# A change to a kernel

A Trainium2 kernel in Tile for eight cores. Each change is traced through the code before it is run; then its result is given, and at the end why.

## The inputs

From the reference program:

~~~python
kernel_name = 'mk_audio_tower_d1_tok_audfeat512_r4_da5b27'
~~~

The reference program's inputs, by name, type and shape, before any split over the cores:

~~~text
x: bfloat16 [32, 750, 128]
L0_tok_W: bfloat16 [2048, 128]
L0_tok_b: bfloat16 [128]
L0_tok_gamma: bfloat16 [128]
L0_tok_beta: bfloat16 [128]
L0_attn_gamma: bfloat16 [128]
L0_attn_w_qkv: bfloat16 [128, 1536]
L0_attn_b_qkv: bfloat16 [1536]
L0_attn_w_a: bfloat16 [128, 512]
L0_attn_b_a: bfloat16 [512]
L0_attn_w_out: bfloat16 [512, 128]
L0_attn_b_out: bfloat16 [128]
L0_ffn_router_w: bfloat16 [16, 128]
L0_ffn_router_b: bfloat16 [16]
L0_ffn_w1: bfloat16 [16, 512, 128]
L0_ffn_b1: bfloat16 [16, 512]
L0_ffn_w2: bfloat16 [16, 128, 512]
L0_ffn_b2: bfloat16 [16, 128]
~~~

## The kernel

This version passes the check below.

~~~python
from concourse import mybir
import concourse.bass as bass
BF = mybir.dt.bfloat16
F32 = mybir.dt.float32
U32 = mybir.dt.uint32
ACT = mybir.ActivationFunctionType
OP = mybir.AluOpType
AX = mybir.AxisListType
B, N, D, H, E, FF = 4, 92, 128, 8, 16, 512
T = B * N
TT = [(0, 128), (128, 128), (256, 112)]
EPS = 1e-5
def input_shard_spec():
    return {"x": (("core_a", "core_b", "hbm"), None, None)}
def kernel(tc, ins, outs):
    nc = tc.nc
    out = outs[0]
    pe, dve, act, pool, sp = nc.tensor, nc.vector, nc.scalar, nc.gpsimd, nc.sync
    with tc.sbuf_pool(name="sb", bufs=1) as sb, tc.psum_pool(name="ps", bufs=1) as ps:
        x = ins["x"][:].flatten_outer_dims()
        x_row = [0, 750, 1500, 2248]
        x_off = [0, 0, 0, 2]
        xT = [sb.tile([128, 1, 752], BF, name=f"xT{b}") for b in range(B)]
        w_tok = [sb.tile([128, 4, D], BF, name=f"wtok{i}") for i in range(4)]
        w_src = ins["L0_tok_W"][:].rearrange("(t d) e -> d t e", d=128)
        vec = sb.tile([82, 128], BF, name="vec")
        wa = sb.tile([128, 512], BF, name="wa")
        wqkv = sb.tile([128, 1536], BF, name="wqkv")
        wout = sb.tile([128, 4, 128], BF, name="wout")
        rwT = sb.tile([128, 1, 16], BF, name="rwT")
        w1T = sb.tile([128, 1, E * FF], BF, name="w1T")
        w2T = sb.tile([128, 4, E * D], BF, name="w2T")
        gam = sb.tile([128, 128], BF, name="gam")
        bet = sb.tile([128, 128], BF, name="bet")
        bout = sb.tile([128, 128], BF, name="bout")
        rb = sb.tile([128, E], BF, name="rb")
        bv = sb.tile([1, 512], BF, name="bv")
        b2 = sb.tile([E, 128], BF, name="b2")
        for i in range(4):
            sp.dma_start_transpose(out=xT[i][:], in_=x[x_row[i]:x_row[i] + 752, :])
            act.dma_start(out=w_tok[i][:], in_=w_src[:, 4 * i:4 * i + 4, :])
        bqkv = ins["L0_attn_b_qkv"]
        act.dma_start(out=vec[0:1, :], in_=ins["L0_tok_b"][:].rearrange("(r p) -> r p", p=128))
        act.dma_start(out=vec[1:2, :], in_=ins["L0_attn_gamma"][:].rearrange("(r p) -> r p", p=128))
        act.dma_start(out=vec[2:10, :], in_=bqkv[0:1024].rearrange("(r p) -> r p", p=128))
        act.dma_start(out=vec[10:14, :], in_=ins["L0_attn_b_a"][:].rearrange("(r p) -> r p", p=128))
        act.dma_start(out=vec[14:78, :], in_=ins["L0_ffn_b1"][:].rearrange("e (c p) -> (e c) p", p=128))
        def bcast(name):
            return ins[name][:].rearrange("(o e) -> o e", o=1).broadcast_to([128, ins[name].shape[0]])
        pool.dma_start(out=gam[:], in_=bcast("L0_tok_gamma"))
        pool.dma_start(out=bet[:], in_=bcast("L0_tok_beta"))
        sp.dma_start(out=wa[:], in_=ins["L0_attn_w_a"][:])
        sp.dma_start(out=wqkv[:], in_=ins["L0_attn_w_qkv"][:])
        pool.dma_start(out=bv[:], in_=bqkv[1024:1536].rearrange("(o e) -> o e", o=1))
        pool.dma_start(out=bout[:], in_=bcast("L0_attn_b_out"))
        pool.dma_start(out=rb[:], in_=bcast("L0_ffn_router_b"))
        pool.dma_start(out=b2[:], in_=ins["L0_ffn_b2"][:])
        sp.dma_start(out=wout[:], in_=ins["L0_attn_w_out"][:].rearrange("(c p) e -> p c e", p=128))
        sp.dma_start_transpose(out=rwT[:], in_=ins["L0_ffn_router_w"][:])
        sp.dma_start_transpose(out=w1T[:], in_=ins["L0_ffn_w1"][:].flatten_outer_dims())
        sp.dma_start_transpose(out=w2T[:], in_=ins["L0_ffn_w2"][:].flatten_outer_dims())
        ident = sb.tile([128, 128], BF, name="ident")
        ones = sb.tile([1, 128], BF, name="ones")
        mask = sb.tile([N, N], F32, name="mask")
        iota = sb.tile([128, E], F32, name="iota")
        half = sb.tile([128, N], F32, name="half")
        pool.memset(ident[:], 0.0)
        pool.affine_select(out=ident[:], in_=ident[:], compare_op=OP.not_equal, fill=1.0, base=0,
                           pattern=[[-1, 128]], channel_multiplier=1)
        pool.memset(mask[:], 0.125)
        pool.affine_select(out=mask[:], in_=mask[:], compare_op=OP.is_ge, fill=0.0, base=0,
                           pattern=[[1, N]], channel_multiplier=-1)
        pool.iota(iota[:], pattern=[[1, E]], base=0, channel_multiplier=0, allow_small_or_imprecise_dtypes=True)
        pool.memset(ones[:], 1.0)
        pool.memset(half[:], 0.5)
        mhalf = sb.tile([128, 3], F32, name="mhalf")
        pool.memset(mhalf[:], -0.5)
        cols = sb.tile([128, 82], F32, name="cols")
        v_ps = ps.tile([128, 128], BF, tag="tr", bufs=2, name="v_ps")
        pe.transpose(v_ps[:, 0:78], vec[0:78, :], ident[0:78, 0:78])
        dve.tensor_copy(cols[:, 0:78], v_ps[:, 0:78])
        ba_half = sb.tile([128, 4], F32, name="ba_half")
        dve.tensor_scalar(ba_half[:], cols[:, 10:14], 0.5, None, op0=OP.mult)
        def big(name):
            return ps.tile([128, 512], F32, tag="big", bufs=4, name=name)
        hT = sb.tile([128, T], BF, name="hT")
        for b in range(B):
            p = big("tok")
            for t in range(16):
                o = x_off[b] + t
                rhs = xT[b][:, 0, o:o + 8 * (N - 1) + 1:8]
                pe.matmul(p[:, 0:N], lhsT=w_tok[t // 4][:, t % 4, :], rhs=rhs, start=(t == 0), stop=(t == 15))
            act.activation(hT[:, b * N:(b + 1) * N], p[:, 0:N], ACT.Gelu, bias=cols[:, 0:1])
        mv1 = sb.tile([128, 3, 2], F32, name="mv1")
        mv2 = sb.tile([128, 3, 2], F32, name="mv2")
        sc = sb.tile([128, 3, 4], F32, name="sc")
        h = sb.tile([128, 3, 128], F32, name="h")
        hn = sb.tile([128, 3, 128], F32, name="hn")
        hb = sb.tile([128, 3, 128], F32, name="hb")
        xn = sb.tile([128, 3, 128], BF, name="xn")
        xnT = sb.tile([128, T], BF, name="xnT")
        def stats(mv, src, i, m):
            st = sb.tile([128, 6], F32, tag="st", bufs=3, name="st")
            dve.bn_stats(st[0:m, :], src)
            dve.bn_aggr(mv[0:m, i, :], st[0:m, :])
        def rsqrt(dst, src, k, op, m):
            pool.tensor_scalar(dst, src, k, None, op0=op)
            pool.tensor_tensor(dst, dst, mhalf[0:m, 0:1], op=OP.pow)
        for i, (o, m) in enumerate(TT):
            tp = ps.tile([128, 128], BF, tag="tr", bufs=2, name="tp")
            pe.transpose(tp[0:m, :], hT[:, o:o + m], ident[:])
            stats(mv1, tp[0:m, :], i, m)
            rsqrt(sc[0:m, i, 0:1], mv1[0:m, i, 1:2], EPS, OP.add, m)
            dve.tensor_scalar(hn[0:m, i, :], tp[0:m, :], mv1[0:m, i, 0:1], sc[0:m, i, 0:1],
                              op0=OP.subtract, op1=OP.mult)
            dve.tensor_tensor(hn[0:m, i, :], hn[0:m, i, :], gam[0:m, :], op=OP.mult)
            dve.tensor_tensor(h[0:m, i, :], hn[0:m, i, :], bet[0:m, :], op=OP.add)
            pool.tensor_tensor(hb[0:m, i, :], h[0:m, i, :], bout[0:m, :], op=OP.add)
            stats(mv2, h[0:m, i, :], i, m)
            s = sc[0:m, i, :]
            rsqrt(s[:, 0:1], mv2[0:m, i, 1:2], EPS, OP.add, m)
            dve.scalar_tensor_tensor(s[:, 1:2], mv2[0:m, i, 1:2], s[:, 0:1], s[:, 0:1], op0=OP.mult, op1=OP.mult)
            rsqrt(s[:, 2:3], s[:, 1:2], 1e-24 / 128.0, OP.max, m)
            dve.tensor_tensor(s[:, 3:4], s[:, 2:3], s[:, 0:1], op=OP.mult)
            dve.tensor_scalar(xn[0:m, i, :], h[0:m, i, :], mv2[0:m, i, 0:1], s[:, 3:4],
                              op0=OP.subtract, op1=OP.mult)
            tq = ps.tile([128, 128], BF, tag="tr", bufs=2, name="tq")
            pe.transpose(tq[:, 0:m], xn[0:m, i, :], ident[0:m, 0:m])
            act.activation(xnT[:, o:o + m], tq[:, 0:m], ACT.Copy, scale=cols[:, 1:2])
        v = sb.tile([N, B, 512], BF, name="v")
        for b in range(B):
            p = big("v")
            pe.matmul(p[0:N, :], lhsT=xnT[:, b * N:(b + 1) * N], rhs=wqkv[:, 1024:1536], start=True, stop=False)
            pe.matmul(p[0:N, :], lhsT=ones[:, 0:N], rhs=bv[:], start=False, stop=True)
            act.activation(v[:, b, :], p[0:N, :], ACT.Copy)
        oT = sb.tile([128, 4, T], BF, name="oT")
        for c in range(4):
            cs = slice(c * 128, (c + 1) * 128)
            pa = big("pa")
            pe.matmul(pa[:, 0:T], lhsT=wa[:, cs], rhs=xnT[:], start=True, stop=True)
            u = sb.tile([128, T], F32, tag="u", bufs=2, name="u")
            act.activation(u[:], pa[:, 0:T], ACT.Tanh, bias=ba_half[:, c:c + 1], scale=0.5)
            dve.tensor_scalar(u[:], u[:], 1.0, 2e-10, op0=OP.add, op1=OP.max)
            A = sb.tile([128, T], F32, tag="A", bufs=2, name="A")
            for b in range(B):
                bs = slice(b * N, (b + 1) * N)
                dve.tensor_tensor_scan(A[:, bs], u[:, bs], half[:], 1.0, op0=OP.mult, op1=OP.mult)
            Ac = sb.tile([128, T], F32, tag="Ac", bufs=2, name="Ac")
            dve.tensor_scalar(Ac[:], A[:], 1e-8, None, op0=OP.max)
            dve.reciprocal(Ac[:], Ac[:])
            pq = big("pq")
            pe.matmul(pq[:, 0:T], lhsT=wqkv[:, c * 128:(c + 1) * 128], rhs=xnT[:], start=True, stop=True)
            qs = sb.tile([128, T], BF, tag="qs", bufs=2, name="qs")
            dve.scalar_tensor_tensor(qs[:], pq[:, 0:T], cols[:, 2 + c:3 + c], A[:], op0=OP.add, op1=OP.mult)
            pk = big("pk")
            pe.matmul(pk[:, 0:T], lhsT=wqkv[:, 512 + c * 128:512 + (c + 1) * 128], rhs=xnT[:], start=True, stop=True)
            ks = sb.tile([128, T], BF, tag="ks", bufs=2, name="ks")
            dve.scalar_tensor_tensor(ks[:], pk[:, 0:T], cols[:, 6 + c:7 + c], Ac[:], op0=OP.add, op1=OP.mult)
            at = []
            for hh in range(2):
                r = slice(hh * 64, (hh + 1) * 64)
                sp_ = big("sim")
                for b in range(B):
                    bs = slice(b * N, (b + 1) * N)
                    pe.matmul(sp_[0:N, bs], lhsT=ks[r, bs], rhs=qs[r, bs], start=True, stop=True)
                a_ = sb.tile([N, B, N], BF, tag="attn", bufs=4, name="attn")
                dve.tensor_tensor(a_[:], sp_[0:N, 0:T].rearrange("p (b n) -> p b n", b=B),
                                  mask[:].rearrange("p (o n) -> p o n", o=1).broadcast_to([N, B, N]), op=OP.mult)
                at.append(a_)
            po = ps.tile([128, 512], F32, tag="y", bufs=2, name="po")
            for hh in range(2):
                hd = 2 * c + hh
                for b in range(B):
                    pe.matmul(po[hh * 64:(hh + 1) * 64, b * N:(b + 1) * N], lhsT=v[:, b, hd * 64:(hd + 1) * 64],
                              rhs=at[hh][:, b, :], start=True, stop=True)
            act.activation(oT[:, c, :], po[:, 0:T], ACT.Copy)
        h2 = sb.tile([128, 3, 128], F32, name="h2")
        acc = sb.tile([128, 3, 128], F32, name="acc")
        xt = sb.tile([128, 3, 128], BF, name="xt")
        xtT = sb.tile([128, T], BF, name="xtT")
        mv3 = sb.tile([128, 3, 2], F32, name="mv3")
        rs3 = sb.tile([128, 3, 1], F32, name="rs3")
        g = sb.tile([128, 3, E], F32, name="g")
        for i, (o, m) in enumerate(TT):
            p = ps.tile([128, 512], F32, tag="y", bufs=2, name="proj")
            for c in range(4):
                pe.matmul(p[0:m, 0:128], lhsT=oT[:, c, o:o + m], rhs=wout[:, c, :], start=(c == 0), stop=(c == 3))
            dve.tensor_tensor(h2[0:m, i, :], p[0:m, 0:128], hb[0:m, i, :], op=OP.add)
            stats(mv3, h2[0:m, i, :], i, m)
            rsqrt(rs3[0:m, i, :], mv3[0:m, i, 1:2], EPS, OP.add, m)
            dve.tensor_scalar(xt[0:m, i, :], h2[0:m, i, :], mv3[0:m, i, 0:1], rs3[0:m, i, :],
                              op0=OP.subtract, op1=OP.mult)
            tq = ps.tile([128, 128], BF, tag="tr", bufs=2, name="tq2")
            pe.transpose(tq[:, 0:m], xt[0:m, i, :], ident[0:m, 0:m])
            act.activation(xtT[:, o:o + m], tq[:, 0:m], ACT.Copy)
        gb = sb.tile([128, 3, E], BF, name="gb")
        gT = sb.tile([E, 3, 128], BF, name="gT")
        for i, (o, m) in enumerate(TT):
            lp = ps.tile([128, 512], F32, tag="y", bufs=2, name="lp")
            pe.matmul(lp[0:m, 0:E], lhsT=xtT[:, o:o + m], rhs=rwT[:, 0, :], start=True, stop=True)
            lg = sb.tile([128, E], F32, tag="lg", bufs=2, name="lg")
            dve.tensor_tensor(lg[0:m, :], lp[0:m, 0:E], rb[0:m, :], op=OP.add)
            m8 = sb.tile([128, 8], F32, tag="m8", bufs=2, name="m8")
            i8 = sb.tile([128, 8], U32, tag="i8", bufs=2, name="i8")
            f8 = sb.tile([128, 8], F32, tag="f8", bufs=2, name="f8")
            dve.max(m8[0:m, :], lg[0:m, :])
            dve.max_index(i8[0:m, :], m8[0:m, :], lg[0:m, :])
            dve.tensor_copy(f8[0:m, :], i8[0:m, :])
            nm = sb.tile([128, 1], F32, tag="nm", bufs=2, name="nm")
            dve.tensor_scalar(nm[0:m, :], m8[0:m, 0:1], -0.5, None, op0=OP.mult)
            pr = sb.tile([128, E], F32, tag="pr", bufs=2, name="pr")
            ssum = sb.tile([128, 1], F32, tag="ssum", bufs=2, name="ssum")
            th = sb.tile([128, E], F32, tag="th", bufs=2, name="th")
            act.activation(th[0:m, :], lg[0:m, :], ACT.Tanh, bias=nm[0:m, :], scale=0.5)
            dve.tensor_scalar(pr[0:m, :], th[0:m, :], -1.0, 1.0, op0=OP.mult, op1=OP.add)
            dve.reciprocal(pr[0:m, :], pr[0:m, :])
            dve.scalar_tensor_tensor(pr[0:m, :], th[0:m, :], 1.0, pr[0:m, :], op0=OP.add, op1=OP.mult)
            dve.tensor_reduce(ssum[0:m, :], pr[0:m, :], axis=AX.X, op=OP.add)
            dve.reciprocal(ssum[0:m, :], ssum[0:m, :])
            e1 = sb.tile([128, E], F32, tag="e1", bufs=2, name="e1")
            dve.tensor_scalar(e1[0:m, :], iota[0:m, :], f8[0:m, 0:1], None, op0=OP.is_equal)
            dve.scalar_tensor_tensor(e1[0:m, :], iota[0:m, :], f8[0:m, 1:2], e1[0:m, :], op0=OP.is_equal, op1=OP.add)
            dve.scalar_tensor_tensor(g[0:m, i, :], e1[0:m, :], ssum[0:m, :], pr[0:m, :], op0=OP.mult, op1=OP.mult)
            dve.tensor_copy(gb[0:m, i, :], g[0:m, i, :])
            tg = ps.tile([128, 128], BF, tag="tr", bufs=2, name="tg")
            pe.transpose(tg[0:E, 0:m], gb[0:m, i, :], ident[0:m, 0:m])
            dve.tensor_copy(gT[:, i, 0:m], tg[0:E, 0:m])
            bp = ps.tile([128, 512], F32, tag="y", bufs=2, name="bp")
            pe.matmul(bp[0:m, 0:128], lhsT=gT[:, i, 0:m], rhs=b2[:], start=True, stop=True)
            dve.tensor_tensor(acc[0:m, i, :], bp[0:m, 0:128], h2[0:m, i, :], op=OP.add)
        NB = 3
        hbuf = [sb.tile([128, 4, 384], BF, name=f"hbuf{k}") for k in range(NB)]
        for k in range(NB):
            pool.memset(hbuf[k][:, :, T:384], 0.0)
        mine = sb.tile([128, 3, 128], BF, name="mine")
        pool.memset(mine[96:128, 2, :], 0.0)
        for e in range(E):
            hx = hbuf[e % NB]
            for c in range(4):
                p = big("ph")
                pe.matmul(p[:, 0:T], lhsT=w1T[:, 0, e * FF + c * 128:e * FF + (c + 1) * 128], rhs=xtT[:],
                          start=True, stop=True)
                act.activation(hx[:, c, 0:T], p[:, 0:T], ACT.Gelu, bias=cols[:, 14 + 4 * e + c:15 + 4 * e + c])
            y = ps.tile([128, 512], F32, tag="y", bufs=2, name="y")
            for i, (o, m) in enumerate(TT):
                for c in range(4):
                    pe.matmul(y[:, i * 128:(i + 1) * 128], lhsT=hx[:, c, o:o + 128],
                              rhs=w2T[:, c, e * D:(e + 1) * D], start=(c == 0), stop=(c == 3))
                dst = acc if e < E - 1 else mine
                dve.scalar_tensor_tensor(dst[0:m, i, :], y[0:m, i * 128:(i + 1) * 128], g[0:m, i, e:e + 1],
                                         acc[0:m, i, :], op0=OP.mult, op1=OP.add)
        every = sb.tile([128, 8, 3, 128], BF, name="every")
        with tc.collective(replica_groups=[list(range(8))], shared_outs=[every[:]], sems=1) as cc:
            (recv,) = cc.sems
            cc.remote_dma_broadcast_einops(every[:].rearrange("p r i d -> p r (i d)"),
                                           mine[:].rearrange("p i d -> p (i d)"), remote_sem=recv,
                                           repeat="R p f -> S p R f")
            cc.wait_inc(recv, 16, acquire=[every[:]])
        of = out[:].rearrange("(r b) n d -> r (b n) d", r=8)
        sp.dma_start(out=of[:, 0:128, :].rearrange("r p d -> p r d"), in_=every[:, :, 0, :])
        act.dma_start(out=of[:, 128:256, :].rearrange("r p d -> p r d"), in_=every[:, :, 1, :])
        sp.dma_start(out=of[:, 256:T, :].rearrange("r p d -> p r d"), in_=every[0:112, :, 2, :])
~~~

## The check

Each version is built for the chip and then run in the instruction-level simulator with its race detector on. The run must end, and the outputs must be finite and agree with the reference within bounds. A version can fail by a data race, a semaphore race, a deadlock, NaN or inf, wrong values, a read of memory that it has not written, or a refusal by the build. The simulator fills memory that was never written with NaN and refuses most reads of bytes that still belong to an earlier tile. Tile gives a tile its slot at its first write; tiles of one tag take their slots in the order in which the code first writes them, while other ready work may be reordered; a deadlock over slots is found when the kernel is built.

## Change 1, to the kernel above

~~~diff
--- before.py
+++ after.py
@@ -1,3 +1,4 @@
+import contextlib
 from concourse import mybir
 import concourse.bass as bass
 BF = mybir.dt.bfloat16
@@ -6,24 +7,34 @@
 ACT = mybir.ActivationFunctionType
 OP = mybir.AluOpType
 AX = mybir.AxisListType
+ENG = mybir.EngineType
 B, N, D, H, E, FF = 4, 92, 128, 8, 16, 512
 T = B * N
 TT = [(0, 128), (128, 128), (256, 112)]
 EPS = 1e-5
+LOG_1E8 = 18.420680743952367
 def input_shard_spec():
     return {"x": (("core_a", "core_b", "hbm"), None, None)}
 def kernel(tc, ins, outs):
     nc = tc.nc
     out = outs[0]
     pe, dve, act, pool, sp = nc.tensor, nc.vector, nc.scalar, nc.gpsimd, nc.sync
-    with tc.sbuf_pool(name="sb", bufs=1) as sb, tc.psum_pool(name="ps", bufs=1) as ps:
+    with contextlib.ExitStack() as ctx:
+        sb = ctx.enter_context(tc.sbuf_pool(name="sb", bufs=1))
+        ps = ctx.enter_context(tc.psum_pool(name="ps", bufs=1))
+        ctx.enter_context(tc.manual_schedule(engines={ENG.Activation, ENG.Pool, ENG.SP}))
+        def big(name):
+            return ps.tile([128, 512], F32, tag="big", bufs=5, name=name)
+        def aux(name, dt=F32):
+            return ps.tile([128, 512 if dt == F32 else 1024], dt, tag="aux", bufs=3, name=name)
         x = ins["x"][:].flatten_outer_dims()
         x_row = [0, 750, 1500, 2248]
         x_off = [0, 0, 0, 2]
         xT = [sb.tile([128, 1, 752], BF, name=f"xT{b}") for b in range(B)]
-        w_tok = [sb.tile([128, 4, D], BF, name=f"wtok{i}") for i in range(4)]
+        w_tok = [sb.tile([128, 8, D], BF, name=f"wtok{i}") for i in range(2)]
         w_src = ins["L0_tok_W"][:].rearrange("(t d) e -> d t e", d=128)
-        vec = sb.tile([82, 128], BF, name="vec")
+        vecA = sb.tile([14, 128], BF, name="vecA")
+        vecB = sb.tile([64, 128], BF, name="vecB")
         wa = sb.tile([128, 512], BF, name="wa")
         wqkv = sb.tile([128, 1536], BF, name="wqkv")
         wout = sb.tile([128, 4, 128], BF, name="wout")
@@ -36,64 +47,77 @@
         rb = sb.tile([128, E], BF, name="rb")
         bv = sb.tile([1, 512], BF, name="bv")
         b2 = sb.tile([E, 128], BF, name="b2")
+        bqkv = ins["L0_attn_b_qkv"]
+        def rows(name):
+            return ins[name][:].rearrange("(r p) -> r p", p=128)
+        def bcast(name):
+            n = ins[name].shape[0]
+            return ins[name][:].rearrange("(o e) -> o e", o=1).broadcast_to([128, n])
         for i in range(4):
             sp.dma_start_transpose(out=xT[i][:], in_=x[x_row[i]:x_row[i] + 752, :])
-            act.dma_start(out=w_tok[i][:], in_=w_src[:, 4 * i:4 * i + 4, :])
-        bqkv = ins["L0_attn_b_qkv"]
-        act.dma_start(out=vec[0:1, :], in_=ins["L0_tok_b"][:].rearrange("(r p) -> r p", p=128))
-        act.dma_start(out=vec[1:2, :], in_=ins["L0_attn_gamma"][:].rearrange("(r p) -> r p", p=128))
-        act.dma_start(out=vec[2:10, :], in_=bqkv[0:1024].rearrange("(r p) -> r p", p=128))
-        act.dma_start(out=vec[10:14, :], in_=ins["L0_attn_b_a"][:].rearrange("(r p) -> r p", p=128))
-        act.dma_start(out=vec[14:78, :], in_=ins["L0_ffn_b1"][:].rearrange("e (c p) -> (e c) p", p=128))
-        def bcast(name):
-            return ins[name][:].rearrange("(o e) -> o e", o=1).broadcast_to([128, ins[name].shape[0]])
+        act.dma_start(out=w_tok[0][:], in_=w_src[:, 0:8, :])
+        act.dma_start(out=w_tok[1][:], in_=w_src[:, 8:16, :])
+        act.dma_start(out=wa[:], in_=ins["L0_attn_w_a"][:])
+        act.dma_start(out=wqkv[:], in_=ins["L0_attn_w_qkv"][:])
+        pool.dma_start(out=vecA[12:13, :], in_=rows("L0_tok_b"))
+        pool.dma_start(out=vecA[13:14, :], in_=rows("L0_attn_gamma"))
+        pool.dma_start(out=vecA[0:8, :], in_=bqkv[0:1024].rearrange("(r p) -> r p", p=128))
+        pool.dma_start(out=vecA[8:12, :], in_=rows("L0_attn_b_a"))
+        ident = sb.tile([128, 128], BF, name="ident")
+        ones = sb.tile([1, 128], BF, name="ones")
+        mask = sb.tile([N, N], F32, name="mask")
+        iota = sb.tile([128, E], F32, name="iota")
+        zero = sb.tile([128, N], F32, name="zero")
+        mhalf = sb.tile([128, 3], F32, name="mhalf")
+        mv1 = sb.tile([128, 3, 2], F32, name="mv1")
+        mv2 = sb.tile([128, 3, 2], F32, name="mv2")
+        mv3 = sb.tile([128, 3, 2], F32, name="mv3")
+        pool.memset(ident[:], 0.0)
+        pool.affine_select(out=ident[:], in_=ident[:], compare_op=OP.not_equal, fill=1.0, base=0,
+                           pattern=[[-1, 128]], channel_multiplier=1)
         pool.dma_start(out=gam[:], in_=bcast("L0_tok_gamma"))
         pool.dma_start(out=bet[:], in_=bcast("L0_tok_beta"))
-        sp.dma_start(out=wa[:], in_=ins["L0_attn_w_a"][:])
-        sp.dma_start(out=wqkv[:], in_=ins["L0_attn_w_qkv"][:])
+        pool.memset(mhalf[:], -0.5)
+        for mv in (mv1, mv2, mv3):
+            pool.memset(mv[:], 1.0)
+        pool.memset(zero[:], 0.0)
+        pool.memset(mask[:], 0.125)
+        pool.affine_select(out=mask[:], in_=mask[:], compare_op=OP.is_ge, fill=0.0, base=0,
+                           pattern=[[1, N]], channel_multiplier=-1)
+        pool.memset(ones[:], 1.0)
+        pool.iota(iota[:], pattern=[[1, E]], base=0, channel_multiplier=0, allow_small_or_imprecise_dtypes=True)
         pool.dma_start(out=bv[:], in_=bqkv[1024:1536].rearrange("(o e) -> o e", o=1))
         pool.dma_start(out=bout[:], in_=bcast("L0_attn_b_out"))
         pool.dma_start(out=rb[:], in_=bcast("L0_ffn_router_b"))
         pool.dma_start(out=b2[:], in_=ins["L0_ffn_b2"][:])
+        NB = 3
+        hbuf = [sb.tile([128, 4, 384], BF, name=f"hbuf{k}") for k in range(NB)]
+        for k in range(NB):
+            pool.memset(hbuf[k][:, :, T:384], 0.0)
+        mine = sb.tile([128, 3, 128], BF, name="mine")
+        pool.memset(mine[96:128, 2, :], 0.0)
         sp.dma_start(out=wout[:], in_=ins["L0_attn_w_out"][:].rearrange("(c p) e -> p c e", p=128))
+        sp.dma_start(out=vecB[:], in_=ins["L0_ffn_b1"][:].rearrange("e (c p) -> (e c) p", p=128))
         sp.dma_start_transpose(out=rwT[:], in_=ins["L0_ffn_router_w"][:])
         sp.dma_start_transpose(out=w1T[:], in_=ins["L0_ffn_w1"][:].flatten_outer_dims())
         sp.dma_start_transpose(out=w2T[:], in_=ins["L0_ffn_w2"][:].flatten_outer_dims())
-        ident = sb.tile([128, 128], BF, name="ident")
-        ones = sb.tile([1, 128], BF, name="ones")
-        mask = sb.tile([N, N], F32, name="mask")
-        iota = sb.tile([128, E], F32, name="iota")
-        half = sb.tile([128, N], F32, name="half")
-        pool.memset(ident[:], 0.0)
-        pool.affine_select(out=ident[:], in_=ident[:], compare_op=OP.not_equal, fill=1.0, base=0,
-                           pattern=[[-1, 128]], channel_multiplier=1)
-        pool.memset(mask[:], 0.125)
-        pool.affine_select(out=mask[:], in_=mask[:], compare_op=OP.is_ge, fill=0.0, base=0,
-                           pattern=[[1, N]], channel_multiplier=-1)
-        pool.iota(iota[:], pattern=[[1, E]], base=0, channel_multiplier=0, allow_small_or_imprecise_dtypes=True)
-        pool.memset(ones[:], 1.0)
-        pool.memset(half[:], 0.5)
-        mhalf = sb.tile([128, 3], F32, name="mhalf")
-        pool.memset(mhalf[:], -0.5)
-        cols = sb.tile([128, 82], F32, name="cols")
-        v_ps = ps.tile([128, 128], BF, tag="tr", bufs=2, name="v_ps")
-        pe.transpose(v_ps[:, 0:78], vec[0:78, :], ident[0:78, 0:78])
-        dve.tensor_copy(cols[:, 0:78], v_ps[:, 0:78])
-        ba_half = sb.tile([128, 4], F32, name="ba_half")
-        dve.tensor_scalar(ba_half[:], cols[:, 10:14], 0.5, None, op0=OP.mult)
-        def big(name):
-            return ps.tile([128, 512], F32, tag="big", bufs=4, name=name)
+        cols = sb.tile([128, 14], F32, name="cols")
+        v_ps = aux("v_ps", BF)
+        pe.transpose(v_ps[:, 0:14], vecA[:], ident[0:14, 0:14])
+        dve.tensor_copy(cols[:], v_ps[:, 0:14])
+        nba = sb.tile([128, 4], F32, name="nba")
+        dve.tensor_scalar(nba[:], cols[:, 8:12], -1.0, None, op0=OP.mult)
         hT = sb.tile([128, T], BF, name="hT")
         for b in range(B):
             p = big("tok")
             for t in range(16):
                 o = x_off[b] + t
                 rhs = xT[b][:, 0, o:o + 8 * (N - 1) + 1:8]
-                pe.matmul(p[:, 0:N], lhsT=w_tok[t // 4][:, t % 4, :], rhs=rhs, start=(t == 0), stop=(t == 15))
-            act.activation(hT[:, b * N:(b + 1) * N], p[:, 0:N], ACT.Gelu, bias=cols[:, 0:1])
-        mv1 = sb.tile([128, 3, 2], F32, name="mv1")
-        mv2 = sb.tile([128, 3, 2], F32, name="mv2")
-        sc = sb.tile([128, 3, 4], F32, name="sc")
+                pe.matmul(p[:, 0:N], lhsT=w_tok[t // 8][:, t % 8, :], rhs=rhs, start=(t == 0), stop=(t == 15))
+            act.activation(hT[:, b * N:(b + 1) * N], p[:, 0:N], ACT.Gelu, bias=cols[:, 12:13])
+        act.preload_act_table_set("natural_log_exp_and_others")
+        r1 = sb.tile([128, 3], F32, name="r1")
+        r2 = sb.tile([128, 3], F32, name="r2")
         h = sb.tile([128, 3, 128], F32, name="h")
         hn = sb.tile([128, 3, 128], F32, name="hn")
         hb = sb.tile([128, 3, 128], F32, name="hb")
@@ -103,145 +127,115 @@
             st = sb.tile([128, 6], F32, tag="st", bufs=3, name="st")
             dve.bn_stats(st[0:m, :], src)
             dve.bn_aggr(mv[0:m, i, :], st[0:m, :])
-        def rsqrt(dst, src, k, op, m):
+        def rsqrt(dst, src, k, op):
             pool.tensor_scalar(dst, src, k, None, op0=op)
-            pool.tensor_tensor(dst, dst, mhalf[0:m, 0:1], op=OP.pow)
-        for i, (o, m) in enumerate(TT):
-            tp = ps.tile([128, 128], BF, tag="tr", bufs=2, name="tp")
-            pe.transpose(tp[0:m, :], hT[:, o:o + m], ident[:])
-            stats(mv1, tp[0:m, :], i, m)
-            rsqrt(sc[0:m, i, 0:1], mv1[0:m, i, 1:2], EPS, OP.add, m)
-            dve.tensor_scalar(hn[0:m, i, :], tp[0:m, :], mv1[0:m, i, 0:1], sc[0:m, i, 0:1],
+            pool.tensor_tensor(dst, dst, mhalf[:], op=OP.pow)
+        for i, (o, m) in enumerate(TT):
+            tp = aux("tp", BF)
+            pe.transpose(tp[0:m, 0:128], hT[:, o:o + m], ident[:])
+            stats(mv1, tp[0:m, 0:128], i, m)
+            dve.scalar_tensor_tensor(hn[0:m, i, :], tp[0:m, 0:128], mv1[0:m, i, 0:1], gam[0:m, :],
+                                     op0=OP.subtract, op1=OP.mult)
+        rsqrt(r1[:], mv1[:, :, 1], EPS, OP.add)
+        for i, (o, m) in enumerate(TT):
+            dve.scalar_tensor_tensor(h[0:m, i, :], hn[0:m, i, :], r1[0:m, i:i + 1], bet[0:m, :],
+                                     op0=OP.mult, op1=OP.add)
+            stats(mv2, h[0:m, i, :], i, m)
+        rsqrt(r2[:], mv2[:, :, 1], 1e-24 / 128.0 * EPS, OP.max)
+        for i, (o, m) in enumerate(TT):
+            dve.tensor_scalar(xn[0:m, i, :], h[0:m, i, :], mv2[0:m, i, 0:1], r2[0:m, i:i + 1],
                               op0=OP.subtract, op1=OP.mult)
-            dve.tensor_tensor(hn[0:m, i, :], hn[0:m, i, :], gam[0:m, :], op=OP.mult)
-            dve.tensor_tensor(h[0:m, i, :], hn[0:m, i, :], bet[0:m, :], op=OP.add)
-            pool.tensor_tensor(hb[0:m, i, :], h[0:m, i, :], bout[0:m, :], op=OP.add)
-            stats(mv2, h[0:m, i, :], i, m)
-            s = sc[0:m, i, :]
-            rsqrt(s[:, 0:1], mv2[0:m, i, 1:2], EPS, OP.add, m)
-            dve.scalar_tensor_tensor(s[:, 1:2], mv2[0:m, i, 1:2], s[:, 0:1], s[:, 0:1], op0=OP.mult, op1=OP.mult)
-            rsqrt(s[:, 2:3], s[:, 1:2], 1e-24 / 128.0, OP.max, m)
-            dve.tensor_tensor(s[:, 3:4], s[:, 2:3], s[:, 0:1], op=OP.mult)
-            dve.tensor_scalar(xn[0:m, i, :], h[0:m, i, :], mv2[0:m, i, 0:1], s[:, 3:4],
-                              op0=OP.subtract, op1=OP.mult)
-            tq = ps.tile([128, 128], BF, tag="tr", bufs=2, name="tq")
+            tq = aux("tq", BF)
             pe.transpose(tq[:, 0:m], xn[0:m, i, :], ident[0:m, 0:m])
-            act.activation(xnT[:, o:o + m], tq[:, 0:m], ACT.Copy, scale=cols[:, 1:2])
-        v = sb.tile([N, B, 512], BF, name="v")
-        for b in range(B):
-            p = big("v")
-            pe.matmul(p[0:N, :], lhsT=xnT[:, b * N:(b + 1) * N], rhs=wqkv[:, 1024:1536], start=True, stop=False)
-            pe.matmul(p[0:N, :], lhsT=ones[:, 0:N], rhs=bv[:], start=False, stop=True)
-            act.activation(v[:, b, :], p[0:N, :], ACT.Copy)
-        oT = sb.tile([128, 4, T], BF, name="oT")
+            act.activation(xnT[:, o:o + m], tq[:, 0:m], ACT.Copy, scale=cols[:, 13:14])
+        L, C, A, Ai = [], [], [], []
         for c in range(4):
-            cs = slice(c * 128, (c + 1) * 128)
             pa = big("pa")
-            pe.matmul(pa[:, 0:T], lhsT=wa[:, cs], rhs=xnT[:], start=True, stop=True)
+            pe.matmul(pa[:, 0:T], lhsT=wa[:, c * 128:(c + 1) * 128], rhs=xnT[:], start=True, stop=True)
             u = sb.tile([128, T], F32, tag="u", bufs=2, name="u")
-            act.activation(u[:], pa[:, 0:T], ACT.Tanh, bias=ba_half[:, c:c + 1], scale=0.5)
-            dve.tensor_scalar(u[:], u[:], 1.0, 2e-10, op0=OP.add, op1=OP.max)
-            A = sb.tile([128, T], F32, tag="A", bufs=2, name="A")
+            act.activation(u[:], pa[:, 0:T], ACT.Exp, bias=nba[:, c:c + 1], scale=-1.0)
+            pool.tensor_scalar(u[:], u[:], 1e10, None, op0=OP.min)
+            L.append(u)
+            C.append(sb.tile([128, T], F32, tag="C", bufs=2, name="C"))
+            A.append(sb.tile([128, T], F32, tag="A", bufs=2, name="A"))
+            Ai.append(sb.tile([128, T], F32, tag="Ai", bufs=2, name="Ai"))
+            act.activation(u[:], u[:], ACT.Ln, bias=1.0)
             for b in range(B):
                 bs = slice(b * N, (b + 1) * N)
-                dve.tensor_tensor_scan(A[:, bs], u[:, bs], half[:], 1.0, op0=OP.mult, op1=OP.mult)
-            Ac = sb.tile([128, T], F32, tag="Ac", bufs=2, name="Ac")
-            dve.tensor_scalar(Ac[:], A[:], 1e-8, None, op0=OP.max)
-            dve.reciprocal(Ac[:], Ac[:])
+                dve.tensor_tensor_scan(C[c][:, bs], u[:, bs], zero[:], 0.0, op0=OP.add, op1=OP.add)
+            pool.tensor_scalar(Ai[c][:], C[c][:], LOG_1E8, None, op0=OP.min)
+            act.activation(A[c][:], C[c][:], ACT.Exp, scale=-1.0)
+            act.activation(Ai[c][:], Ai[c][:], ACT.Exp)
+            if c == 0:
+                v = sb.tile([N, B, 512], BF, name="v")
+                for b in range(B):
+                    p = big("v")
+                    pe.matmul(p[0:N, :], lhsT=xnT[:, b * N:(b + 1) * N], rhs=wqkv[:, 1024:1536], start=True, stop=False)
+                    pe.matmul(p[0:N, :], lhsT=ones[:, 0:N], rhs=bv[:], start=False, stop=True)
+                    act.activation(v[:, b, :], p[0:N, :], ACT.Copy)
+                oT = sb.tile([128, 4, T], BF, name="oT")
             pq = big("pq")
             pe.matmul(pq[:, 0:T], lhsT=wqkv[:, c * 128:(c + 1) * 128], rhs=xnT[:], start=True, stop=True)
             qs = sb.tile([128, T], BF, tag="qs", bufs=2, name="qs")
-            dve.scalar_tensor_tensor(qs[:], pq[:, 0:T], cols[:, 2 + c:3 + c], A[:], op0=OP.add, op1=OP.mult)
+            dve.scalar_tensor_tensor(qs[:], pq[:, 0:T], cols[:, c:c + 1], A[c][:], op0=OP.add, op1=OP.mult)
             pk = big("pk")
             pe.matmul(pk[:, 0:T], lhsT=wqkv[:, 512 + c * 128:512 + (c + 1) * 128], rhs=xnT[:], start=True, stop=True)
             ks = sb.tile([128, T], BF, tag="ks", bufs=2, name="ks")
-            dve.scalar_tensor_tensor(ks[:], pk[:, 0:T], cols[:, 6 + c:7 + c], Ac[:], op0=OP.add, op1=OP.mult)
+            dve.scalar_tensor_tensor(ks[:], pk[:, 0:T], cols[:, 4 + c:5 + c], Ai[c][:], op0=OP.add, op1=OP.mult)
             at = []
             for hh in range(2):
                 r = slice(hh * 64, (hh + 1) * 64)
-                sp_ = big("sim")
+                sim = big("sim")
                 for b in range(B):
                     bs = slice(b * N, (b + 1) * N)
-                    pe.matmul(sp_[0:N, bs], lhsT=ks[r, bs], rhs=qs[r, bs], start=True, stop=True)
+                    pe.matmul(sim[0:N, bs], lhsT=ks[r, bs], rhs=qs[r, bs], start=True, stop=True)
                 a_ = sb.tile([N, B, N], BF, tag="attn", bufs=4, name="attn")
-                dve.tensor_tensor(a_[:], sp_[0:N, 0:T].rearrange("p (b n) -> p b n", b=B),
+                dve.tensor_tensor(a_[:], sim[0:N, 0:T].rearrange("p (b n) -> p b n", b=B),
                                   mask[:].rearrange("p (o n) -> p o n", o=1).broadcast_to([N, B, N]), op=OP.mult)
                 at.append(a_)
-            po = ps.tile([128, 512], F32, tag="y", bufs=2, name="po")
+            po = aux("po")
             for hh in range(2):
                 hd = 2 * c + hh
                 for b in range(B):
                     pe.matmul(po[hh * 64:(hh + 1) * 64, b * N:(b + 1) * N], lhsT=v[:, b, hd * 64:(hd + 1) * 64],
                               rhs=at[hh][:, b, :], start=True, stop=True)
             act.activation(oT[:, c, :], po[:, 0:T], ACT.Copy)
+        act.preload_act_table_set("gelu_and_others")
+        for i, (o, m) in enumerate(TT):
+            pool.tensor_tensor(hb[0:m, i, :], h[0:m, i, :], bout[0:m, :], op=OP.add)
         h2 = sb.tile([128, 3, 128], F32, name="h2")
         acc = sb.tile([128, 3, 128], F32, name="acc")
         xt = sb.tile([128, 3, 128], BF, name="xt")
         xtT = sb.tile([128, T], BF, name="xtT")
-        mv3 = sb.tile([128, 3, 2], F32, name="mv3")
-        rs3 = sb.tile([128, 3, 1], F32, name="rs3")
+        r3 = sb.tile([128, 3], F32, name="r3")
         g = sb.tile([128, 3, E], F32, name="g")
         for i, (o, m) in enumerate(TT):
-            p = ps.tile([128, 512], F32, tag="y", bufs=2, name="proj")
+            p = aux("proj")
             for c in range(4):
                 pe.matmul(p[0:m, 0:128], lhsT=oT[:, c, o:o + m], rhs=wout[:, c, :], start=(c == 0), stop=(c == 3))
             dve.tensor_tensor(h2[0:m, i, :], p[0:m, 0:128], hb[0:m, i, :], op=OP.add)
             stats(mv3, h2[0:m, i, :], i, m)
-            rsqrt(rs3[0:m, i, :], mv3[0:m, i, 1:2], EPS, OP.add, m)
-            dve.tensor_scalar(xt[0:m, i, :], h2[0:m, i, :], mv3[0:m, i, 0:1], rs3[0:m, i, :],
+        rsqrt(r3[:], mv3[:, :, 1], EPS, OP.add)
+        for i, (o, m) in enumerate(TT):
+            dve.tensor_scalar(xt[0:m, i, :], h2[0:m, i, :], mv3[0:m, i, 0:1], r3[0:m, i:i + 1],
                               op0=OP.subtract, op1=OP.mult)
-            tq = ps.tile([128, 128], BF, tag="tr", bufs=2, name="tq2")
+            tq = aux("tq2", BF)
             pe.transpose(tq[:, 0:m], xt[0:m, i, :], ident[0:m, 0:m])
             act.activation(xtT[:, o:o + m], tq[:, 0:m], ACT.Copy)
-        gb = sb.tile([128, 3, E], BF, name="gb")
-        gT = sb.tile([E, 3, 128], BF, name="gT")
-        for i, (o, m) in enumerate(TT):
-            lp = ps.tile([128, 512], F32, tag="y", bufs=2, name="lp")
-            pe.matmul(lp[0:m, 0:E], lhsT=xtT[:, o:o + m], rhs=rwT[:, 0, :], start=True, stop=True)
-            lg = sb.tile([128, E], F32, tag="lg", bufs=2, name="lg")
-            dve.tensor_tensor(lg[0:m, :], lp[0:m, 0:E], rb[0:m, :], op=OP.add)
-            m8 = sb.tile([128, 8], F32, tag="m8", bufs=2, name="m8")
-            i8 = sb.tile([128, 8], U32, tag="i8", bufs=2, name="i8")
-            f8 = sb.tile([128, 8], F32, tag="f8", bufs=2, name="f8")
-            dve.max(m8[0:m, :], lg[0:m, :])
-            dve.max_index(i8[0:m, :], m8[0:m, :], lg[0:m, :])
-            dve.tensor_copy(f8[0:m, :], i8[0:m, :])
-            nm = sb.tile([128, 1], F32, tag="nm", bufs=2, name="nm")
-            dve.tensor_scalar(nm[0:m, :], m8[0:m, 0:1], -0.5, None, op0=OP.mult)
-            pr = sb.tile([128, E], F32, tag="pr", bufs=2, name="pr")
-            ssum = sb.tile([128, 1], F32, tag="ssum", bufs=2, name="ssum")
-            th = sb.tile([128, E], F32, tag="th", bufs=2, name="th")
-            act.activation(th[0:m, :], lg[0:m, :], ACT.Tanh, bias=nm[0:m, :], scale=0.5)
-            dve.tensor_scalar(pr[0:m, :], th[0:m, :], -1.0, 1.0, op0=OP.mult, op1=OP.add)
-            dve.reciprocal(pr[0:m, :], pr[0:m, :])
-            dve.scalar_tensor_tensor(pr[0:m, :], th[0:m, :], 1.0, pr[0:m, :], op0=OP.add, op1=OP.mult)
-            dve.tensor_reduce(ssum[0:m, :], pr[0:m, :], axis=AX.X, op=OP.add)
-            dve.reciprocal(ssum[0:m, :], ssum[0:m, :])
-            e1 = sb.tile([128, E], F32, tag="e1", bufs=2, name="e1")
-            dve.tensor_scalar(e1[0:m, :], iota[0:m, :], f8[0:m, 0:1], None, op0=OP.is_equal)
-            dve.scalar_tensor_tensor(e1[0:m, :], iota[0:m, :], f8[0:m, 1:2], e1[0:m, :], op0=OP.is_equal, op1=OP.add)
-            dve.scalar_tensor_tensor(g[0:m, i, :], e1[0:m, :], ssum[0:m, :], pr[0:m, :], op0=OP.mult, op1=OP.mult)
-            dve.tensor_copy(gb[0:m, i, :], g[0:m, i, :])
-            tg = ps.tile([128, 128], BF, tag="tr", bufs=2, name="tg")
-            pe.transpose(tg[0:E, 0:m], gb[0:m, i, :], ident[0:m, 0:m])
-            dve.tensor_copy(gT[:, i, 0:m], tg[0:E, 0:m])
-            bp = ps.tile([128, 512], F32, tag="y", bufs=2, name="bp")
-            pe.matmul(bp[0:m, 0:128], lhsT=gT[:, i, 0:m], rhs=b2[:], start=True, stop=True)
-            dve.tensor_tensor(acc[0:m, i, :], bp[0:m, 0:128], h2[0:m, i, :], op=OP.add)
-        NB = 3
-        hbuf = [sb.tile([128, 4, 384], BF, name=f"hbuf{k}") for k in range(NB)]
-        for k in range(NB):
-            pool.memset(hbuf[k][:, :, T:384], 0.0)
-        mine = sb.tile([128, 3, 128], BF, name="mine")
-        pool.memset(mine[96:128, 2, :], 0.0)
-        for e in range(E):
+        b1c = sb.tile([128, 64], F32, name="b1c")
+        b_ps = aux("b_ps", BF)
+        pe.transpose(b_ps[:, 0:64], vecB[:], ident[0:64, 0:64])
+        dve.tensor_copy(b1c[:], b_ps[:, 0:64])
+        def expert_up(e):
             hx = hbuf[e % NB]
             for c in range(4):
                 p = big("ph")
                 pe.matmul(p[:, 0:T], lhsT=w1T[:, 0, e * FF + c * 128:e * FF + (c + 1) * 128], rhs=xtT[:],
                           start=True, stop=True)
-                act.activation(hx[:, c, 0:T], p[:, 0:T], ACT.Gelu, bias=cols[:, 14 + 4 * e + c:15 + 4 * e + c])
-            y = ps.tile([128, 512], F32, tag="y", bufs=2, name="y")
+                act.activation(hx[:, c, 0:T], p[:, 0:T], ACT.Gelu, bias=b1c[:, 4 * e + c:4 * e + c + 1])
+        def expert_down(e):
+            hx = hbuf[e % NB]
+            y = aux("y")
             for i, (o, m) in enumerate(TT):
                 for c in range(4):
                     pe.matmul(y[:, i * 128:(i + 1) * 128], lhsT=hx[:, c, o:o + 128],
@@ -249,14 +243,55 @@
                 dst = acc if e < E - 1 else mine
                 dve.scalar_tensor_tensor(dst[0:m, i, :], y[0:m, i * 128:(i + 1) * 128], g[0:m, i, e:e + 1],
                                          acc[0:m, i, :], op0=OP.mult, op1=OP.add)
-        every = sb.tile([128, 8, 3, 128], BF, name="every")
-        with tc.collective(replica_groups=[list(range(8))], shared_outs=[every[:]], sems=1) as cc:
-            (recv,) = cc.sems
-            cc.remote_dma_broadcast_einops(every[:].rearrange("p r i d -> p r (i d)"),
-                                           mine[:].rearrange("p i d -> p (i d)"), remote_sem=recv,
-                                           repeat="R p f -> S p R f")
-            cc.wait_inc(recv, 16, acquire=[every[:]])
+        lp = aux("lp")
+        th = sb.tile([128, 3, E], F32, name="th")
+        nm = sb.tile([128, 3], F32, name="nm")
+        lg = sb.tile([128, 3, E], F32, name="lg")
+        m8 = sb.tile([128, 3, 8], F32, name="m8")
+        for i, (o, m) in enumerate(TT):
+            pe.matmul(lp[0:m, i * E:(i + 1) * E], lhsT=xtT[:, o:o + m], rhs=rwT[:, 0, :], start=True, stop=True)
+        for i, (o, m) in enumerate(TT):
+            dve.tensor_tensor(lg[0:m, i, :], lp[0:m, i * E:(i + 1) * E], rb[0:m, :], op=OP.add)
+            dve.max(m8[0:m, i, :], lg[0:m, i, :])
+            dve.tensor_scalar(nm[0:m, i:i + 1], m8[0:m, i, 0:1], -0.5, None, op0=OP.mult)
+            act.activation(th[0:m, i, :], lg[0:m, i, :], ACT.Tanh, bias=nm[0:m, i:i + 1], scale=0.5)
+        expert_up(0)
+        gb = sb.tile([128, 3, E], BF, name="gb")
+        gT = sb.tile([E, 3, 128], BF, name="gT")
+        pr = sb.tile([128, 3, E], F32, name="pr")
+        for i, (o, m) in enumerate(TT):
+            i8 = sb.tile([128, 8], U32, tag="i8", bufs=2, name="i8")
+            f8 = sb.tile([128, 8], F32, tag="f8", bufs=2, name="f8")
+            ssum = sb.tile([128, 1], F32, tag="ssum", bufs=2, name="ssum")
+            e1 = sb.tile([128, E], F32, tag="e1", bufs=2, name="e1")
+            dve.tensor_scalar(pr[0:m, i, :], th[0:m, i, :], -1.0, 1.0, op0=OP.mult, op1=OP.add)
+            dve.reciprocal(pr[0:m, i, :], pr[0:m, i, :])
+            dve.scalar_tensor_tensor(pr[0:m, i, :], th[0:m, i, :], 1.0, pr[0:m, i, :], op0=OP.add, op1=OP.mult)
+            dve.tensor_reduce(ssum[0:m, :], pr[0:m, i, :], axis=AX.X, op=OP.add)
+            dve.reciprocal(ssum[0:m, :], ssum[0:m, :])
+            dve.max_index(i8[0:m, :], m8[0:m, i, :], lg[0:m, i, :])
+            dve.tensor_copy(f8[0:m, :], i8[0:m, :])
+            dve.tensor_scalar(e1[0:m, :], iota[0:m, :], f8[0:m, 0:1], None, op0=OP.is_equal)
+            dve.scalar_tensor_tensor(e1[0:m, :], iota[0:m, :], f8[0:m, 1:2], e1[0:m, :], op0=OP.is_equal, op1=OP.add)
+            dve.scalar_tensor_tensor(g[0:m, i, :], e1[0:m, :], ssum[0:m, :], pr[0:m, i, :], op0=OP.mult, op1=OP.mult)
+            dve.tensor_copy(gb[0:m, i, :], g[0:m, i, :])
+            tg = aux("tg", BF)
+            pe.transpose(tg[0:E, 0:m], gb[0:m, i, :], ident[0:m, 0:m])
+            dve.tensor_copy(gT[:, i, 0:m], tg[0:E, 0:m])
+            bp = aux("bp")
+            pe.matmul(bp[0:m, 0:128], lhsT=gT[:, i, 0:m], rhs=b2[:], start=True, stop=True)
+            dve.tensor_tensor(acc[0:m, i, :], bp[0:m, 0:128], h2[0:m, i, :], op=OP.add)
+        for e in range(E):
+            if e + 1 < E:
+                expert_up(e + 1)
+            expert_down(e)
+        every = sb.tile([128, 3, 8, 128], BF, name="every")
         of = out[:].rearrange("(r b) n d -> r (b n) d", r=8)
-        sp.dma_start(out=of[:, 0:128, :].rearrange("r p d -> p r d"), in_=every[:, :, 0, :])
-        act.dma_start(out=of[:, 128:256, :].rearrange("r p d -> p r d"), in_=every[:, :, 1, :])
-        sp.dma_start(out=of[:, 256:T, :].rearrange("r p d -> p r d"), in_=every[0:112, :, 2, :])
+        with tc.collective(replica_groups=[list(range(8))], shared_outs=[every[:]], sems=3) as cc:
+            for i, (o, m) in enumerate(TT):
+                cc.remote_dma_broadcast_einops(every[:, i], mine[:, i], remote_sem=cc.sems[i],
+                                               repeat="R p f -> S p R f")
+            for i, (o, m) in enumerate(TT):
+                cc.wait_inc(cc.sems[i], 16, acquire=[every[:, i]])
+        for i, (o, m) in enumerate(TT):
+            sp.dma_start(out=of[:, o:o + m, :].rearrange("r p d -> p r d"), in_=every[0:m, i])
~~~

### Trace

1. Hunks in order, without judgement.
   - Header: `contextlib`, `ENG` and `LOG_1E8` are new. `manual_schedule` is entered for Activation, Pool and SP.
   - PSUM tags become `big` (5 slots) and `aux` (3 slots).
   - `w_tok` becomes two tiles of eight taps. `vec` splits into `vecA` [14,128] and `vecB` [64,128].
   - Loads move between queues. Constants, `hbuf` and `mine` memsets move to the front. `half` becomes `zero`, and `mv1..3` get a memset to 1.0.
   - `cols` is renumbered and `nba` replaces `ba_half`.
   - LayerNorm: `rsqrt` runs once over [128,3].
   - Gate: tanh and a product scan become Exp, Ln, a sum scan and two Exps, with tags `u`, `C`, `A`, `Ai`.
   - Router: `lp` shares one bank over three groups, and expert code is split into `expert_up` and `expert_down`.
   - Gather: `every` is [128,3,8,128], with three broadcasts on three semaphores and three output stores, all on SP.

2. PSUM space. `big` has 5 slots of 512 × 4 = 2048 B. `aux` has 3 slots, either 512 F32 or 1024 BF, both 2048 B. That is 8 banks, and the Trainium skill gives 8 per partition. It fits exactly, and no other PSUM tag remains.

3. Column numbers. `vecA[0:8]` takes 1024 bias values, `vecA[8:12]` takes 512 values of b_a, row 12 is tok_b and row 13 gamma. All 14 rows are written before `pe.transpose(v_ps[:, 0:14], vecA[:], ident[0:14, 0:14])`.
   Readers: q uses `cols[:, c:c + 1]` (0..3), k uses `cols[:, 4 + c:5 + c]` (4..7), `nba` uses 8:12, Gelu uses 12:13, and the xnT scale uses 13:14. Each lands on its row.
   `vecB` holds 16 × 4 = 64 rows; `b1c[:, 4 * e + c:...]` for e=15, c=3 reads column 63. Correct.

4. Taps. `w_tok[t // 8][:, t % 8, :]` for t=0, 7, 8, 15 gives tiles 0, 0, 1, 1 at 0, 7, 0, 7. The loads cover 0:8 and 8:16, so all sixteen taps are in place.

5. Does the batched `rsqrt` read unwritten bytes? `mv1[:, :, 1]` reads 128 partitions × 3, while tile i=2 fills only 112 partitions. `pool.memset(mv[:], 1.0)` fills all three statistics tiles ahead of `bn_aggr`; Tile orders that overwrite. Partitions 112 to 127 yield finite values nobody reads. `mhalf[:]` is [128,3], the operand shape. All operands are SBUF, as the Pool engine requires.

6. LayerNorm algebra. `hn = (tp - mean) * gam`, then `h = hn * r1 + bet`, equal to the old order. The old second scale was rsqrt(max(var/(var+EPS), 1e-24/128)) times rsqrt(var+EPS), which is 1/sqrt(var) above the floor. The new one is rsqrt(max(var, 7.8e-32)), representable in fp32. `xn` agrees for ordinary variances. `hb` is written after the attention loop from `h` and `bout`, and is first read in the `proj` loop, later.

7. Gate algebra. `ACT.Exp` with `bias=nba`, `scale=-1.0` gives e^(-z-ba). After min 1e10, Ln with bias 1.0 gives -log(sigmoid), capped near 23.03, matching the old floor of 1e-10. The scan was (u × state) × half from 1.0; it becomes (u + state) + zero from 0.0, a running sum C per batch.
   A = e^-C. Ai = e^min(C, 18.42) = 1/max(A, 1e-8). The old `Ac` was the same quantity.
   Could something overflow? Exp is infinite only for arguments above about 88, and `OP.min` then returns 1e10. C up to 92 × 23 ≈ 2119 gives A = 0, as the old product underflowed. At C=18 a relative error of 1e-6 in C costs about 2e-5, below bf16 rounding of `qs` and `ks`.

8. Activation tables. Is each function's set active? The Trainium skill says a load is placed before every activation that needs one and that `natural_log_exp_and_others` holds exp and ln, while copies are in every set. In that section only Exp, Ln and Copy run. Afterwards Gelu and Tanh run, which the first version also mixed. Whether Tanh is in `gelu_and_others` is not stated; a needed load is covered by the same placement. Ln's 1.0 bias is an immediate, which the skill lists as permitted.

9. Slots in the attention loop. `u`, `C`, `A`, `Ai` have 2 slots each. u0, u1, then u2 needs u0's last reader, the scan of c=0. Although the lists keep Python handles, only `C[c]`, `A[c]` and `Ai[c]` of the current trip are read. C2 waits for the reads of C0 by `pool.tensor_scalar(Ai[c][:], C[c][:], ...)` and by Exp, both earlier in code.
   `big` at c=0: pa0, v0..v3 take five slots. pq0 takes pa0's slot, freed by the first Exp; pk0 and two `sim` tiles take v0..v2's, freed by the Copies, which for their data wait only on matmuls. At c=1, pa1 follows in tag order. No circle.

10. Can the fixed order on Activation, Pool and SP lock up? Activation for one c: Exp u, Ln (waits for Pool's min), Exp A (waits for the scan), Exp Ai (waits for Pool's second min), v copies at c=0, then oT copy. Pool: min u, min Ai. Each wait points to an instruction written earlier, on c=0, c=2 and c=3 alike. Pool's early DMAs and memsets have no late producer. SP's loads precede its stores. The written order satisfies every dependency.

11. `aux` order. v_ps, tp×3, tq×3, po×4, proj×3, tq2×3, b_ps, lp, then tg and bp alternating, then y. `tp` is consumed by `hn` inside its own trip, so none is held across the joint `rsqrt`. `lp` is held until the third add into `lg`, leaving two slots for tg0 and bp0, and the adds come before them. No tile needs a fourth slot simultaneously.

12. `lp` groups in one bank: columns 0:16, 16:32 and 32:48, each a single matmul with `start=True`. The skill says a first matmul clears bits over the bank, not data, so completed groups keep their values. The reads are written after all three matmuls and Tile serializes the two engines on one bank.

13. Experts. `expert_up(0)`, then e=0: up(1), down(0); e=7: up(8), down(7); e=15: down(15). Buffers (e+1)%3 and e%3 differ. up(3) rewrites buffer 0 after down(0) has been written in code, so Tile orders the reuse. The tail columns 368:384 were zeroed at the front, and Gelu writes only 0:T. For i=2, `y` rows 112..127 are finite and unread. `g` and `acc` are complete before down(0).

14. Router pieces. `nm`, `lg`, `m8`, `th` are written on 0:m of index i, and read on the same slice. `max` and `max_index` see 16 values and 8 outputs as earlier. `pr`, `e1`, `ssum` keep their formulas.

15. Gather. `every[:, i]` is [128,8,128], `mine[:, i]` is [128,128], matching `"R p f -> S p R f"`. Each broadcast has its own `cc.sems[i]`, so a wait of 16 cannot be filled by another broadcast. The skill warns against sharing one semaphore between DMAs in flight, and here no two of a core's own three broadcasts share one. `mine[112:128, 2]` comes from the early memset of 96:128, and the vector write of 96:112 is later. Stores read `every[0:m, i]` under `acquire=[every[:, i]]`. Layout: [m,8,128] against `"r p d -> p r d"` agrees. How the collective places its readiness signals under `manual_schedule` is not printed; nothing shown makes it circular.

16. Weighing. SBUF growth is small: `C` adds 2 × 1472 B, and the other additions are minor. No fault was found. The riskiest new access is the full-height `rsqrt` over `mv1[:, :, 1]`, closed by `pool.memset(mv[:], 1.0)`. The residual doubt is the fixed engine order with the collective. The forecast is a pass.

Verdict before the run: it passes the check (chance of passing: 80 in 100).

### Result

The version passed the check.

## Why change 1 passed

A near version produced NaN or inf:

~~~text
concourse.bass_interp.WorkerFailure: Worker process crashed during simulation: 1 (exit code 1), 2 (exit code 1), 3 (exit code 1), 4 (exit code 1), 5 (exit code 1), 6 (exit code 1), 7 (exit code 1), 8 (exit code 1)
Worker 1 raised bass_rust.NonfiniteError: dt.float32@C_313_set:[[368, 128], [1, 368]]_acted has 785 nonfinite elements, 1.6665251358695652%
(The other workers' errors are in this exception's `raised`, and on stderr.)
~~~

From that version to this one:

~~~diff
--- before.py
+++ after.py
@@ -13,4 +13,5 @@
 TT = [(0, 128), (128, 128), (256, 112)]
 EPS = 1e-5
+LOG_1E8 = 18.420680743952367
 def input_shard_spec():
     return {"x": (("core_a", "core_b", "hbm"), None, None)}
@@ -163,7 +164,7 @@
                 bs = slice(b * N, (b + 1) * N)
                 dve.tensor_tensor_scan(C[c][:, bs], u[:, bs], zero[:], 0.0, op0=OP.add, op1=OP.add)
+            pool.tensor_scalar(Ai[c][:], C[c][:], LOG_1E8, None, op0=OP.min)
             act.activation(A[c][:], C[c][:], ACT.Exp, scale=-1.0)
-            act.activation(Ai[c][:], C[c][:], ACT.Exp)
-            pool.tensor_scalar(Ai[c][:], Ai[c][:], 1e8, None, op0=OP.min)
+            act.activation(Ai[c][:], Ai[c][:], ACT.Exp)
             if c == 0:
                 v = sb.tile([N, B, 512], BF, name="v")
~~~

The place most likely to break was the exponential of the summed log gates. The code lets C reach about 92 × 23.026 ≈ 2118, since `u` is capped at 1e10 before Ln. fp32 Exp overflows near 88.7.

`pool.tensor_scalar(Ai[c][:], C[c][:], LOG_1E8, None, op0=OP.min)` bounds the argument first, so `act.activation(Ai[c][:], Ai[c][:], ACT.Exp)` yields at most about 1e8. The other exponential uses `scale=-1.0` on a non-negative sum and can only underflow.

The near version ran `act.activation(Ai[c][:], C[c][:], ACT.Exp)` and clamped to 1e8 afterwards. Its message names the acted value of a C tile, whose pattern of steps and counts covers 128 partitions of 368 elements, with 785 nonfinite elements: 785 / 47104 is 1.6665%. The message does not say which of the two Exps, but the diff does: the Exp with `scale=-1.0` is the same in both versions and passes here, and only the positive one, which can overflow, was changed. The simulator objected at the activation, so a later `OP.min` could not rescue it.

The deciding rule, that a nonfinite intermediate fails even when a later instruction would bound it, comes from the message; the order of clamp and Exp comes from the code. The first version had no such Exp: it multiplied tanh gates, then took `dve.reciprocal` of A floored at 1e-8. The near version on a chip: not run.

The trace in hindsight. The forecast was right. Step 7 decided it by writing Ai as "e^min(C, 18.42)", the clamped argument, but without noting that the order matters.

Step 7 is false in "Exp is infinite only for arguments above about 88, and `OP.min` then returns 1e10" as a closing reason: the near version's message shows an infinite Exp result failing before any clamp. The first Exp into `u` is clamped only afterwards; it survived because these inputs kept it finite, as the pass shows. Step 7's "≈ 2119" is 2118: 92 × 23.026.

Step 16 names the full-height `rsqrt` as the riskiest new access and leaves its doubt with the collective; it does not weigh the clamp order, which is where the near version failed. The pass settles, for the checker, step 15's doubt about the collective under `manual_schedule`.

To carry over. When a product is rewritten as an exponential of a running sum, check that each Exp's argument is bounded before the instruction; the checker rejects an infinite intermediate even if the next instruction clamps it.
